# A change to a kernel

A Trainium2 kernel in raw Bass. Each change is traced through the code before it is run; then its result is given, and at the end why.

## The inputs

From the reference program:

~~~python
kernel_name = 'mk_decoder_postln_d1_seqx_r8_44c269'
~~~

The reference program's inputs, by name, type and shape:

~~~text
x: float32 [32, 64, 256]
ctx_512: float32 [32, 64, 64]
L0_attn_Wq: float32 [192, 256]
L0_attn_Wk: float32 [192, 256]
L0_attn_Wv: float32 [384, 256]
L0_attn_Wa: float32 [6, 256]
L0_attn_Wb: float32 [6, 256]
L0_attn_A_log: float32 [6]
L0_attn_dt_bias: float32 [6]
L0_attn_conv_q_w: float32 [192, 1, 4]
L0_attn_conv_k_w: float32 [192, 1, 4]
L0_attn_conv_v_w: float32 [384, 1, 4]
L0_attn_Wg: float32 [384, 256]
L0_attn_norm_w: float32 [64]
L0_attn_Wo: float32 [256, 384]
L0_xattn_q_norm_w: float32 [256]
L0_xattn_k_norm_w: float32 [64]
L0_xattn_w_out: float32 [256, 256]
L0_ffn_wa: float32 [256, 16]
L0_ffn_rg: float32 [16, 256, 128]
L0_ffn_rgb: float32 [16, 128]
L0_ffn_rw1: float32 [16, 256, 128]
L0_ffn_rb1: float32 [16, 128]
L0_ffn_rw2: float32 [16, 128, 256]
L0_ffn_rb2: float32 [16, 256]
L0_ffn_sg: float32 [2, 256, 128]
L0_ffn_sgb: float32 [2, 128]
L0_ffn_sw1: float32 [2, 256, 128]
L0_ffn_sb1: float32 [2, 128]
L0_ffn_sw2: float32 [2, 128, 256]
L0_ffn_sb2: float32 [2, 256]
~~~

## The kernel

This version passes the check below. Parts that the changes do not touch are left out, as marked.

~~~python
from contextlib import ExitStack
import numpy as np
import concourse.bass as bass
from concourse import mybir
F32 = mybir.dt.float32
BF16 = mybir.dt.bfloat16
U32 = mybir.dt.uint32
ALU = mybir.AluOpType
ACT = mybir.ActivationFunctionType
AXX = mybir.AxisListType.X
B, T, D = 32, 64, 256
NTOK = B * T
P = 128
NT = NTOK // P
KD = D // P
H, DK, DV = 6, 32, 64
HH = H // 2
KR = HH * DK
HV = H * DV
KSZ = 4
GT = 512
NG = NTOK // GT
SPG = GT // P
SEQG = GT // T
NCH = 7
ROWS = [KR] * 4 + [P] * 3
# ... lines 27 to 31 left out
E, SH, F = 16, 2, 128
NE = E + SH
NSLOT = 48
EW = 2 * KD * F + D
# ... lines 36 to 38 left out
C_ID = 0
# ... lines 40 to 52 left out
C_PRE = C_TILE + NSLOT
C_ONE = C_PRE + P
NCONST = C_ONE + P
def constants():
# ... lines 57 to 78 left out
    c[:, C_TILE:C_TILE + NSLOT] = np.arange(NSLOT)[None, :]
# ... lines 80 to 92 left out
def at(count):
    return count + HEAD
def alone(eng):
    eng.nop(nofuse=True)
# ... lines 97 to 101 left out
def build(nc, xt_d, x_d, ctx_d, consts_d, row_d, col_d, wc_d, wg_d, wo_d, wout_d, wa_d, wexp_d, bias_d, out_d):
    with ExitStack() as ctx:
# ... lines 104 to 106 left out
        def counted(engine, name):
            s = ctx.enter_context(nc.semaphore(name))
            engine_sems[engine].append(s)
            return s
# ... lines 111 to 117 left out
        bias_dr = nc.dram_tensor("bias_dr", [3, E * 2 * F + NE * D], BF16, kind="Internal").ap()
        slots_dr = nc.dram_tensor("slots_dr", [(NSLOT + 4) * P, D], F32, kind="Internal").ap()
        expert_dr = nc.dram_tensor("expert_dr", [NSLOT * P, D], F32, kind="Internal").ap()
        inverse_dr = nc.dram_tensor("inverse_dr", [B, 2, BL, 2, HH * BL], F32, kind="Internal").ap()
        BPC = (E * 2 * F + NE * D) // P
# ... lines 123 to 126 left out
        onesb = sb("onesb", P, BF16)
        negb = sb("negb", 2 * T, BF16)
        xT = sb("xT", KD * NTOK)
        xn = sb("xn", NT * D)
        arena = sb("arena", 4 * NTOK)
# ... lines 132 to 141 left out
        brow = sb("brow", E * 2 * F, BF16)
# ... lines 143 to 149 left out
        ident = consts[:, C_ID:C_ID + P]
        tmask = consts[:, C_TM:C_TM + T]
        ps = ctx.enter_context(nc.psum_tensor("ps", [P, 8, 512], F32))
        x3 = xn[:].rearrange("p (n d) -> p n d", d=D)
# ... lines 154 to 168 left out
        s_xt = [dma_sem(f"xt_in{g}") for g in range(NG)]
# ... lines 170 to 194 left out
        xs = work[:, 0:KD * GT].rearrange("p (k n) -> p k n", k=KD)
        ybuf = work[:, 1024:1024 + 4 * GT].rearrange("p (j n) -> p j n", j=4)
        vs = work[:, 3072:3072 + 3 * GT].rearrange("p (j n) -> p j n", j=3)
        sqs = work[:, 4608:4608 + 4 * GT].rearrange("p (j n) -> p j n", j=4)
        ssb = work[:, 6656:6656 + GT]
# ... lines 200 to 219 left out
        rb = arena[:, 0:HH * BL * BL].rearrange("p (h i t) -> p h i t", h=HH, i=BL)
        nb_flat = arena[:, HH * BL * BL:2 * HH * BL * BL]
# ... lines 222 to 226 left out
        def invert(eng, sem, h0, nh, tmp):
# ... lines 228 to 232 left out
            for k, t in enumerate(range(BL - 1, 0, -1)):
# ... lines 234 to 239 left out
                eng.tensor_tensor(nb[:, h0:h0 + nh, 0:t, t:BL], nb[:, h0:h0 + nh, 0:t, t:BL], prod,
                                  ALU.subtract).then_inc(sem, 1)
# ... lines 242 to 245 left out
        wsol = arena[:, 6144:6912].rearrange("p (u c) -> p u c", u=2)
        ysb = arena[:, 6912:7680].rearrange("p (u c) -> p u c", u=2)
# ... lines 248 to 284 left out
        kblk = arena[:, 0:4096].rearrange("p (u f h n) -> p u f h n", u=2, f=2, h=8)
        prob = arena[:, 4096:6144].rearrange("p (u f h k) -> p u f h k", u=2, f=2, h=8)
        probT = arena[:, 6144:8192].rearrange("p (u f c) -> p u f c", u=2, f=2)
# ... lines 288 to 300 left out
        sd2 = stats[:, 2 * NT:3 * NT]
# ... lines 302 to 323 left out
        s_sub = counted("dve", "shifted_scores_ready")
        s_exp = counted("act", "exponentials_ready")
        s_sum = counted("dve", "row_sums_step")
        s_pr = counted("dve", "probabilities_ready")
        s_pt = counted("pe", "probabilities_turned")
        s_pte = counted("act", "probabilities_turned_in_sbuf")
        s_pv = counted("pe", "softmax_outputs_ready")
        s_ove = counted("act", "softmax_outputs_in_sbuf")
        s_xp = counted("pe", "softmax_projected")
        s_xr2 = counted("dve", "second_residual_added")
# ... lines 334 to 340 stand in the diff
        s_ln2a = counted("act", "second_layernorm_deviation_ready")
        s_ln2d = counted("dve", "second_layernorm_scale_ready")
        x2T3 = xT3
        wres = vsg
# ... lines 345 to 352 stand in the diff
            return arena[:, 3072 + k * NT * E:3072 + (k + 1) * NT * E].rearrange("p (n e) -> p n e", e=E)
        elog, aff, lower, pick, pick2, spare, chosen, cum, cum2, slot = (route(k) for k in range(10))
        elog_flat = arena[:, 3072:3072 + NT * E]
        best = arena[:, 5632:5632 + 8 * NT].rearrange("p (k n) -> p k n", k=8)
        w_flat = arena[:, 5632 + 5 * NT:5632 + 7 * NT]
        byexp = arena[:, 5760:5760 + 8 * E].rearrange("p (k e) -> p k e", k=8)
        by_tile = arena[:, 6468:6468 + NSLOT * E].rearrange("p (j e) -> p j e", e=E)
        expert_f = arena[:, 7236:7236 + NSLOT]
        bn3 = arena[:, 7284:7332].rearrange("p (b t c) -> p b t c", b=2, t=4)
        mv3 = arena[:, 7332:7348].rearrange("p (b t c) -> p b t c", b=2, t=4)
        sd3 = arena[:, 7348:7356].rearrange("p (b t) -> p b t", b=2)
        ri3 = arena[:, 7356:7364].rearrange("p (b t) -> p b t", b=2)
        ob = arena[:, 0:2 * 4 * D].rearrange("p (b c) -> p b c", b=2)
        slots_i = sb("slots_i", 2 * NT, U32)
        idxs = sb("idxs", 2 * 8, U32)
        expert_i = sb("expert_i", NSLOT, U32)
        W4 = 4
        xg = work[:, 0:W4 * D].rearrange("p (v c) -> p v c", v=W4)
        xgT = work[:, 1024:1024 + W4 * D].rearrange("p (v k n) -> p v k n", v=W4, k=KD)
        geb = work[:, 2048:2048 + W4 * F].rearrange("p (v c) -> p v c", v=W4)
        yhb = work[:, 2560:2560 + W4 * F].rearrange("p (v c) -> p v c", v=W4)
        yTb = work[:, 3072:3072 + W4 * F].rearrange("p (v c) -> p v c", v=W4)
        yob = work[:, 3584:3584 + W4 * D].rearrange("p (v c) -> p v c", v=W4)
# ... lines 376 to 381 left out
        s_xg = [dma_sem(f"slot_rows_in{v}") for v in range(W4)]
        s_yout = [dma_sem(f"slot_rows_out{v}") for v in range(W4)]
# ... lines 384 to 390 left out
        s_xgt = counted("pe", "slot_rows_turned")
        s_xge = counted("act", "slot_rows_turned_in_sbuf")
        s_hh = counted("pe", "slot_hidden_ready")
        s_gg = counted("act", "slot_gate_ready")
        s_yh = counted("dve", "slot_product_ready")
        s_yt = counted("pe", "slot_product_turned")
        s_yte = counted("dve", "slot_product_turned_in_sbuf")
        s_yo = counted("pe", "slot_output_ready")
        s_yoe = counted("act", "slot_output_in_sbuf")
        s_f1 = counted("dve", "expert_rows_added")
        s_rw = dma_sem("router_weights_in")
# ... lines 402 to 408 stand in the diff
        s_ge = counted("act", "gate_branch_ready")
        s_yy = counted("dve", "hidden_product_ready")
        s_eot = counted("pe", "expert_output_tile_ready")
        s_ac = counted("dve", "expert_output_added")
        s_bn3 = counted("dve", "last_layernorm_stats_step")
        s_sd3 = counted("act", "last_layernorm_deviation_ready")
        s_ri3 = counted("dve", "last_layernorm_scale_ready")
        s_ob = counted("dve", "output_rows_ready")
        PIN = 4
        block = ctx.enter_context(nc.Block())
        @block.sync
        def _(sp):
            for v in range(W4):
                sp.sem_inc(s_yout[v], 16)
# ... lines 423 to 428 left out
            sp.dma_start(xT3[:, :, 0:GT], xt_d.rearrange("(k p) n -> p k n", k=KD)[:, :, 0:GT]).then_inc(s_xt[0], 16)
            sp.dma_start(wg3, wg_d.rearrange("(k p) c -> p k c", k=KD)).then_inc(s_wg, 16)
            sp.dma_start(wc3, wc_d.rearrange("(k p) c -> p k c", k=KD)).then_inc(s_wg, 16)
            for g in range(1, NG):
                sp.dma_start(xT3[:, :, g * GT:(g + 1) * GT],
                             xt_d.rearrange("(k p) n -> p k n", k=KD)[:, :, g * GT:(g + 1) * GT]).then_inc(s_xt[g], 16)
# ... lines 435 to 441 left out
            for j in range(NSLOT + 2):
                sp.dma_start(slots_dr[j * P:(j + 1) * P], zero[:]).then_inc(s_zero_in, 16)
# ... lines 444 to 446 left out
            sp.dma_start(brow[0:3, :], bias_dr[:, 0:E * 2 * F]).then_inc(s_brow, 16)
            with sp.Fori(0, NT // 2) as i:
# ... lines 449 to 472 left out
            with sp.Fori(0, NT // 4) as k:
# ... lines 474 to 484 left out
            with sp.Fori(0, NT // 2) as i:
# ... lines 486 to 491 left out
                                     ctx_d.rearrange("(n s k) c -> n k s c", s=2, k=T)[bass.ds(n, 1)]
                                     .rearrange("n k s c -> (n k) s c")).then_inc(s_vin[u], 16)
            sp.wait_ge(s_og, at(NT))
            sp.wait_ge(s_rsd, at(NT))
            for e in range(0, E, 4):
                sp.dma_start(wres[:, e * EW:(e + 4) * EW].rearrange("p (e c) -> p e c", e=4),
                             wexp_d[e:e + 4].rearrange("e p c -> p e c")).then_inc(s_wr, 16)
            sp.dma_start(wsh, wexp_d[E:NE].rearrange("e p c -> p e c")).then_inc(s_rw, 16)
            sp.dma_start(wab[:].rearrange("p (k e) -> p k e", k=KD),
                         wa_d.rearrange("(k p) e -> p k e", k=KD)).then_inc(s_rw, 16)
# ... lines 502 to 518 stand in the diff
                    sp.wait_ge(s_ob, at(m + 1))
                    sp.dma_start(out_d[bass.ds(m * 4 * P, 4 * P)].rearrange("(t p) d -> p t d", p=P),
                                 ob[:, b, :].rearrange("p (t d) -> p t d", t=4)).then_inc(s_out[b], 16)
# ... lines 522 to 528 stand in the diff
            pe.wait_ge(s_cst, 48)
            pe.wait_ge(s_wg, 32)
            for g in range(NG):
                pe.wait_ge(s_xt[g], 16)
            with pe.Fori(0, NG) as g:
                pe.wait_ge(s_xs, at(g + 1))
                alone(pe)
                for m in range(SPG):
                    pe.wait_ge(s_gev, at(SPG * g + m - 1))
                    alone(pe)
                    for k in range(KD):
# ... lines 540 to 542 left out
                def turn_values(j):
# ... lines 544 to 551 left out
                    for m in range(SPG):
                        mm = pe.transpose(ps[:, 6, m * P:(m + 1) * P], vs[:, j, m * P:(m + 1) * P], ident)
                    mm.then_inc(s_vtr, 1)
                for j in range(NCH):
                    pe.wait_ge(s_conv, at(bank_free(j, g)))
                    alone(pe)
                    for k in range(KD):
                        mm = pe.matmul(ps[0:ROWS[j], BANK[j], :], wc3[:, k, CH0[j]:CH0[j] + ROWS[j]],
                                       xT3[:, k, bass.ds(g * GT, GT)], start=(k == 0), stop=(k == KD - 1))
# ... lines 561 to 574 left out
                for m in range(SPG):
                    mm = pe.transpose(ps[:, 6, m * P:(m + 1) * P], ssb[:, m * P:(m + 1) * P], ident)
                mm.then_inc(s_sst, 1)
            pe.wait_ge(s_n2, at(NG))
            pe.wait_ge(s_gev, at(NT))
            pe.wait_ge(s_conv, at(NCH * NG))
            pe.wait_ge(s_idb, at(3))
            alone(pe)
            with pe.Fori(0, NT // 2) as i:
# ... lines 584 to 661 left out
            def turn_heads(i):
                for u in range(2):
# ... lines 664 to 666 left out
                    for k in range(3):
                        mm = pe.transpose(ps[:, 6 + u, k * P:(k + 1) * P], og[:, u, k * P:(k + 1) * P], ident)
# ... lines 669 to 688 left out
            with pe.Fori(0, NT // 4 - 1) as k:
# ... lines 690 to 697 left out
            def turn_keys_queries(i):
                for u in range(2):
# ... lines 700 to 702 left out
                    pe.wait_ge(s_xr2, at(n - 5))
                    alone(pe)
                    for w, src in enumerate((kx, qr)):
                        for f in range(2):
                            c = 2 * P * w + P * f
                            mm = pe.transpose(ps[:, u, c:c + P], src[:, u, f * P:(f + 1) * P], ident)
# ... lines 709 to 725 left out
            def turn_probabilities(i):
                for u in range(2):
                    n = 2 * i + u
                    for f in range(2):
# ... lines 730 to 732 left out
                        for c in range(4):
                            mm = pe.transpose(ps[:, 6 + f, c * P:(c + 1) * P],
                                              prob[:, u, f, 2 * c:2 * c + 2, :].rearrange("p h k -> p (h k)"), ident)
                        mm.then_inc(s_pt, 1)
            def attend_softmax(i, last=False):
                for u in range(2):
                    n = 2 * i + u
                    pe.wait_ge(s_vb, at(n + 1))
                    if not last:
# ... lines 742 to 763 left out
            with pe.Fori(0, NT // 2 - 2) as i:
                score(i + 1)
                turn_keys_queries(i + 2)
                turn_probabilities(i)
                attend_softmax(i)
                project_softmax(i)
            score(NT // 2 - 1)
            turn_probabilities(NT // 2 - 2)
            attend_softmax(NT // 2 - 2, last=True)
            project_softmax(NT // 2 - 2)
            turn_probabilities(NT // 2 - 1)
# ... lines 775 to 799 stand in the diff
                        pe.wait_ge(s_yy, at(SH * (g - 1) + e + 1))
                    for w in range(2):
                        for c in range(KD):
                            o = w * KD * F + c * F
                            mm = pe.matmul(ps[:, 2 * w + e, :], wsh[:, e, o:o + F], x2T3[:, c, g * GT:(g + 1) * GT],
                                           start=(c == 0), stop=(c == KD - 1))
                    mm.then_inc(s_h, 1)
            def shared_outputs(g):
                pe.wait_ge(s_yy, at(SH * (g + 1)))
                for t in range(SPG):
                    if g > 0:
                        pe.wait_ge(s_ac, at(SPG * (g - 1) + t + 1))
                    o = ps[:, 4 + t, 0:D]
                    for e in range(SH):
                        pe.matmul(o, onesb[0:3, :], brow2[0:3, (E + e) * D:(E + e + 1) * D], start=(e == 0), stop=False)
                    for e in range(SH):
# ... lines 816 to 824 stand in the diff
            pe.matmul(ps[:, 7, 0:NT * E], consts[:, C_ONE:C_ONE + P], chosen.rearrange("p n e -> p (n e)"),
                      start=True, stop=True).then_inc(s_pre, 1)
            shared_hidden(1)
            pe.wait_ge(s_slots, at(1))
            for g in range(NG):
                shared_outputs(g)
                if g + 2 < NG:
                    shared_hidden(g + 2)
            pe.wait_ge(s_ac, at(NT))
            pe.wait_ge(s_yy, at(SH * NG))
# ... lines 835 to 856 stand in the diff
                    for k in range(KD):
# ... lines 858 to 876 stand in the diff
            act.wait_ge(s_cst, 48)
            with act.Fori(0, NG) as g:
                def first_tap(j):
                    act.wait_ge(s_proj, at(NCH * g + j + 1))
                    act.wait_ge(s_silu, at(bank_free(j, g)))
                    act.activation(ybuf[0:ROWS[j], BANK[j], :], ps[0:ROWS[j], BANK[j], :], ACT.Copy,
                                   scale=taps[0:ROWS[j], j, KSZ - 1:KSZ]).then_inc(s_tap0, 1)
                def silu(j):
                    act.wait_ge(s_conv, at(NCH * g + j + 1))
                    if j < 4:
                        dst = arena[0:KR, bass.ds(g * GT + j * NTOK, GT)]
# ... lines 888 to 891 left out
                for m in range(SPG):
                    n = SPG * g + m
                    act.wait_ge(s_gmm, at(n + 1))
                    act.activation(sg[:, bass.ds(n * HV, HV)], ps[:, 4 + m % 2, 0:HV], ACT.Silu)
                    act.activation(ab[:, bass.ds(n * 2 * H, 2 * H)], ps[:, 4 + m % 2, HV:NGATE],
                                   ACT.Copy).then_inc(s_gev, 1)
# ... lines 898 to 904 left out
                act.activation(ssb, ps[:, 7, :], ACT.Copy).then_inc(s_ssev, 1)
                for j in range(3):
                    act.wait_ge(s_vtr, at(3 * g + j + 1))
                    act.activation(
                        vt[:, bass.ds(SPG * HV * g, SPG * HV)].rearrange("p (m c) -> p m c", m=SPG)[:, :, j * P:(j + 1) * P],
                        ps[:, 6, :].rearrange("p (m c) -> p m c", m=SPG), ACT.Copy).then_inc(s_vev, 1)
            a_t, b_t = tab(T_A), tab(T_B)
            act.wait_ge(s_gd, at(2))
            act.activation(a_t, a_t, ACT.Exp, scale=-1.0).then_inc(s_gk, 1)
            act.activation(b_t, ab3[:, :, H:2 * H], ACT.Exp, scale=-1.0).then_inc(s_gk, 1)
            act.activation(rowp[:, R_ALOG:R_ALOG + H], rowp[:, R_ALOG:R_ALOG + H], ACT.Exp).then_inc(s_gk, 1)
# ... lines 916 to 920 left out
            act.activation(tab(T_RQ).rearrange("p (n h) -> p n h", h=H), n23[:, :, 0:H],
                           ACT.Sqrt, scale=float(DK)).then_inc(s_gk, 1)
            with act.Fori(0, NT // 2) as i:
                for u in range(2):
                    n = 2 * i + u
                    act.wait_ge(s_kmm, at(n - 1))
                    for f in range(2):
                        ins = act.activation(kst[0:KR, u, f, :], arena[0:KR, bass.ds(n * P + (2 + f) * NTOK, P)], ACT.Copy)
# ... lines 929 to 931 left out
                    act.activation(est[:, u].rearrange("p h t -> p (h t)"), ps[:, u, 0:H * T], ACT.Exp).then_inc(s_e, 1)
            act.wait_ge(s_zero, at(2))
            act.wait_ge(s_kd, at(2))
            act.activation(rk, rk, ACT.Sqrt, bias=eps, scale=1.0 / CKV).then_inc(s_ka, 1)
            act.wait_ge(s_zero, at(3))
            def keep_solves(i):
                for u in range(2):
# ... lines 939 to 941 left out
                    act.activation(wsol[:, u, :], ps[:, u, 0:HV], ACT.Copy).then_inc(s_w, 1)
            def keep_coupling(i):
                for u in range(2):
# ... lines 945 to 947 left out
                    act.activation(ysb[:, u, :], ps[:, 2 + u, 0:HV], ACT.Copy).then_inc(s_y, 1)
            def head_roots(i):
                for u in range(2):
                    n = 2 * i + u
                    act.wait_ge(s_ms, at(n + 1))
                    act.activation(ms[:, u, :], ms[:, u, :], ACT.Sqrt, bias=eps, scale=1.0 / DV).then_inc(s_rms, 1)
            def keep_heads(i):
                for u in range(2):
# ... lines 956 to 958 left out
                    act.activation(ogT[:, u].rearrange("p k n -> p (k n)"), ps[:, 6 + u, 0:3 * P], ACT.Copy).then_inc(s_ote, 1)
# ... lines 960 to 967 left out
            with act.Fori(0, NT // 2 - 1) as i:
# ... lines 969 to 977 left out
            act.activation(rq_tab, rq_tab, ACT.Sqrt, bias=eps16, scale=float(HD)).then_inc(s_rqa, 1)
            def keep_keys_queries(i):
                for u in range(2):
# ... lines 981 to 984 left out
                    act.activation(kqT[:, u].rearrange("p w f n -> p (w f n)"), ps[:, u, :], ACT.Copy).then_inc(s_kqe, 1)
            def exponentials(i):
                for u in range(2):
                    n = 2 * i + u
                    for f in range(2):
                        act.wait_ge(s_sub, at(2 * n + f + 1))
                        alone(act)
                        act.activation(prob[:, u, f], prob[:, u, f], ACT.Exp,
                                       scale=rq_tab[:, bass.ds(n, 1)]).then_inc(s_exp, 1)
            def keep_probabilities(i):
                for u in range(2):
                    n = 2 * i + u
                    for f in range(2):
                        act.wait_ge(s_pt, at(2 * n + f + 1))
                        act.wait_ge(s_pv, at(n - 1))
                        act.activation(probT[:, u, f, :], ps[:, 6 + f, :], ACT.Copy).then_inc(s_pte, 1)
            def keep_attended(i):
                for u in range(2):
# ... lines 1003 to 1005 left out
                    act.activation(oT[:, u].rearrange("p f n -> p (f n)"), ps[:, u, 0:D], ACT.Copy).then_inc(s_ove, 1)
            def spread_keys(i):
                for u in range(2):
# ... lines 1009 to 1011 left out
                    act.activation(kx[:, u, :].rearrange("p (g r c) -> p g r c", g=NKV, r=4),
                                   over(krope[:, bass.ds(n * CKV, CKV)].rearrange("p (g c) -> p g c", g=NKV), 2, 4),
                                   ACT.Copy).then_inc(s_kx, 1)
# ... lines 1015 to 1019 left out
            keep_keys_queries(1)
            with act.Fori(0, NT // 2 - 2) as i:
                spread_keys(i + 2)
                keep_keys_queries(i + 2)
                keep_probabilities(i)
                exponentials(i + 1)
                keep_attended(i)
            keep_probabilities(NT // 2 - 2)
            exponentials(NT // 2 - 1)
            keep_attended(NT // 2 - 2)
            keep_probabilities(NT // 2 - 1)
# ... lines 1031 to 1054 stand in the diff
                if 1 <= g < NG - 1:
                    stage_rows(g + 1)
                for e in range(SH):
                    m = SH * g + e
                    act.wait_ge(s_h, at(m + 1))
                    if g > 0:
# ... lines 1061 to 1082 stand in the diff
                    act.wait_ge(s_bn3, at(8 * (m + 1)))
                    act.wait_ge(s_ri3, at(m - 1))
                    act.activation(sd3[:, b, :], mv3[:, b, :, 1], ACT.Sqrt, bias=eps).then_inc(s_sd3, 1)
        @block.vector
        def _(dve):
            start_counts(dve, "dve")
            dve.wait_ge(s_cst, 48)
            dve.memset(zero[:], 0.0).then_inc(s_bs, 1)
            dve.memset(onesb[:], 1.0).then_inc(s_idb, 1)
            dve.tensor_copy(idb[:], ident).then_inc(s_idb, 1)
            dve.tensor_copy(negb[:], consts[:, C_NEG:C_NEG + 2 * T]).then_inc(s_idb, 1)
            dve.wait_ge(s_brow, 16)
            for k in range(3):
                if k > 0:
                    dve.wait_ge(s_bs, at(2 * k))
                    dve.tensor_tensor(bsp[:, k * BPC:(k + 1) * BPC], bsp[:, (k - 1) * BPC:k * BPC],
                                      bsb[:, (k - 1) * BPC:k * BPC], ALU.subtract).then_inc(s_bs, 1)
                    dve.wait_ge(s_bs, at(2 * k + 1))
                dve.tensor_copy(bsb[:, k * BPC:(k + 1) * BPC], bsp[:, k * BPC:(k + 1) * BPC]).then_inc(s_bs, 1)
            with dve.Fori(0, NG) as g:
# ... lines 1103 to 1115 left out
                for f in range(2):
                    ins = dve.tensor_copy(
                        n2[:, bass.ds(SPG * 2 * H * g, SPG * 2 * H)].rearrange(
                            "p (m q f h) -> p m q f h", m=SPG, q=2, f=2)[:, :, :, f, :],
                        ps[:, 6, :].rearrange("p (m q f c) -> p m q f c", m=SPG, q=2, f=2)[:, :, :, f, 0:HH])
# ... lines 1121 to 1130 left out
            dve.wait_ge(s_n2, at(NG))
# ... lines 1132 to 1145 left out
            with dve.Fori(0, NT // 2) as i:
                for u in range(2):
                    n = 2 * i + u
                    dve.wait_ge(s_kmm, at(n - 1))
                    for f in range(2):
                        ins = dve.tensor_tensor(blk[0:KR, u, f, 1], over(arena[0:KR, bass.ds(n * P + f * NTOK, P)], 1, HH),
# ... lines 1152 to 1180 left out
            def finish_solution(i):
                for u in range(2):
                    n = 2 * i + u
                    dve.wait_ge(s_z, at(n + 1))
                    dve.tensor_tensor(wsol[:, u, :], wsol[:, u, :], ps[:, 4 + u, 0:HV], ALU.subtract).then_inc(s_w2, 1)
# ... lines 1186 to 1205 left out
            def add_residual(i):
                for u in range(2):
# ... lines 1208 to 1210 left out
                    dve.tensor_tensor(xr[:, u, :], ps[:, u, 0:D], xn[:, bass.ds(n * D, D)], ALU.add).then_inc(s_xr, 1)
# ... lines 1212 to 1220 left out
            def norm_rows(i):
                for u in range(2):
# ... lines 1223 to 1226 left out
                    dve.tensor_scalar(xn[:, bass.ds(n * D, D)], xr[:, u, :], mv[:, u, 0:1], rsd[:, u, :],
                                      ALU.subtract, ALU.mult).then_inc(s_x1, 1)
# ... lines 1229 to 1234 left out
            with dve.Fori(0, NT // 2 - 1) as i:
# ... lines 1236 to 1247 left out
            def shift_scores(i):
                for u in range(2):
                    n = 2 * i + u
                    for f in range(2):
# ... lines 1252 to 1256 left out
                        dve.tensor_tensor(prob[:, u, f], sc, over(mxs[:, u, f], 2, T), ALU.subtract).then_inc(s_sub, 1)
# ... lines 1258 to 1269 left out
            def add_softmax(i):
                for u in range(2):
# ... lines 1272 to 1274 left out
                    row = xn[:, bass.ds(n * D, D)]
                    dve.tensor_tensor(row, ps[:, u, D:2 * D], row, ALU.add).then_inc(s_xr2, 1)
                    dve.wait_ge(s_xr2, at(n + 1))
                    alone(dve)
                    dve.bn_stats(bn2[:, u, :], row).then_inc(s_bn2, 1)
# ... lines 1280 to 1282 left out
                    dve.wait_ge(s_bn2, at(2 * n + 2))
                    alone(dve)
                    dve.tensor_copy(mv2_flat[:, bass.ds(2 * n, 2)], mv2s[:, u, :]).then_inc(s_mv2, 1)
            shift_scores(0)
            with dve.Fori(0, NT // 2 - 1) as i:
                normalise(i)
                shift_scores(i + 1)
                add_softmax(i)
            normalise(NT // 2 - 1)
            add_softmax(NT // 2 - 1)
# ... lines 1293 to 1316 stand in the diff
            for k, sel in enumerate((pick, pick2)):
                routed(dve.tensor_reduce(best[:, k], left, AXX, ALU.max))
                routed(dve.tensor_tensor(lower, left, over(best[:, k], 2, E), ALU.is_lt))
                routed(dve.scalar_tensor_tensor(lower, lower, 64.0, iota, ALU.mult, ALU.add))
                routed(dve.tensor_reduce(best[:, 2], lower, AXX, ALU.min))
                routed(dve.tensor_tensor(sel, iota, over(best[:, 2], 2, E), ALU.is_equal))
                if k == 0:
                    routed(dve.scalar_tensor_tensor(spare, sel, -4.0, left, ALU.mult, ALU.add))
                    left = spare
            dve.tensor_tensor(chosen, pick, pick2, ALU.add).then_inc(s_mask, 1)
            def shared_products(g):
                for e in range(SH):
                    m = SH * g + e
                    dve.wait_ge(s_ge, at(m + 1))
                    if g > 0:
                        dve.wait_ge(s_eot, at(SPG * g))
                    dve.scalar_tensor_tensor(ybf[:, e, :], ps[:, 2 + e, :], colp[:, E + e + W_B1:E + e + W_B1 + 1],
                                             hbuf[:, e, :], ALU.add, ALU.mult).then_inc(s_yy, 1)
            def shared_sums(g):
                dve.wait_ge(s_xst, at(g + 1))
                for t in range(SPG):
                    n = SPG * g + t
                    dve.wait_ge(s_eot, at(n + 1))
                    row = xn[:, n * D:(n + 1) * D]
                    dve.scalar_tensor_tensor(row, row, 2.0, ps[:, 4 + t, 0:D], ALU.mult, ALU.add).then_inc(s_ac, 1)
            shared_products(0)
            dve.wait_ge(s_pre, at(1))
            routed(dve.tensor_copy(slot, ps[:, 6, 0:NT * E].rearrange("p (n e) -> p n e", e=E)))
            routed(dve.tensor_copy(cum, ps[:, 7, 0:NT * E].rearrange("p (n e) -> p n e", e=E)))
            routed(dve.tensor_tensor(slot, slot, cum, ALU.subtract))
# ... lines 1347 to 1355 left out
            routed(dve.tensor_tensor(spare, over(upto[:, NT - 1], 2, NT), over(consts[:, C_K128:C_K128 + NT], 1, E), ALU.is_gt))
            routed(dve.tensor_reduce(byexp[:, 0], spare, AXX, ALU.add))
            routed(dve.tensor_copy(byexp[:, 1], byexp[:, 0]))
            last = running_sum(byexp[:, 1], byexp[:, 2], E)
            routed(dve.tensor_tensor(byexp[:, 3], last, byexp[:, 0], ALU.subtract))
            routed(dve.tensor_scalar(byexp[:, 3], byexp[:, 3], float(P), None, ALU.mult))
            routed(dve.tensor_tensor(slot, slot, over(byexp[:, 3], 1, NT), ALU.add))
            for k, sel in enumerate((pick, pick2)):
                routed(dve.tensor_tensor(lower, sel, slot, ALU.mult))
                routed(dve.tensor_reduce(best[:, 3 + k], lower, AXX, ALU.add))
                routed(dve.tensor_copy(slots_i[:].rearrange("p (n k) -> p n k", k=2)[:, :, k], best[:, 3 + k]))
            routed(dve.tensor_tensor(by_tile, over(last, 1, NSLOT), over(consts[:, C_TILE:C_TILE + NSLOT], 2, E), ALU.is_le))
            routed(dve.tensor_reduce(expert_f, by_tile, AXX, ALU.add))
            routed(dve.tensor_scalar(expert_f, expert_f, float(E - 1), None, ALU.min))
            dve.tensor_copy(expert_i[:], expert_f).then_inc(s_slots, 1)
            routed(dve.tensor_tensor(best[:, 3], best[:, 0], best[:, 1], ALU.add))
# ... lines 1372 to 1393 stand in the diff
                for t in range(4):
                    n = 4 * m + t
                    row = xn[:, bass.ds(n * D, D)]
                    for k in range(2):
                        if k > 0:
                            dve.wait_ge(s_f1, at(2 * n + 1))
                        dve.scalar_tensor_tensor(row, got[:, b, 2 * t + k, :], w_flat[:, bass.ds(n + k * NT, 1)], row,
                                                 ALU.mult, ALU.add).then_inc(s_f1, 1)
                for t in range(4):
                    n = 4 * m + t
                    dve.wait_ge(s_f1, at(2 * n + 2))
                    alone(dve)
                    dve.bn_stats(bn3[:, b, t], xn[:, bass.ds(n * D, D)]).then_inc(s_bn3, 1)
# ... lines 1407 to 1411 left out
            def norm_last(i, b):
# ... lines 1413 to 1417 left out
                for t in range(4):
                    n = 4 * m + t
                    ins = dve.tensor_scalar(ob[:, b, t * D:(t + 1) * D], xn[:, bass.ds(n * D, D)], mv3[:, b, t, 0:1],
                                            ri3[:, b, t:t + 1], ALU.subtract, ALU.mult)
                ins.then_inc(s_ob, 1)
            with dve.Fori(0, NT // 8) as i:
# ... lines 1424 to 1428 left out
        def _(pool):
            start_counts(pool, "pool")
            pool.wait_ge(s_cst, 48)
            for g in range(NG):
# ... lines 1433 to 1436 left out
            for b in range(2):
                pool.dma_start(slots_dr[(NSLOT + 2 + b) * P:(NSLOT + 3 + b) * P], zero[:]).then_inc(s_scat[b], 16)
            with pool.Fori(0, NG) as g:
                pool.wait_ge(s_gmm, at(SPG * g))
                pool.tensor_copy(xs, xT3[:, :, bass.ds(g * GT, GT)]).then_inc(s_xs, 1)
                for j in range(4):
                    pool.wait_ge(s_silu, at(NCH * g + j + 1))
                    pool.wait_ge(s_ss, at(g))
                    src = arena[0:KR, bass.ds(g * GT + j * NTOK, GT)]
                    pool.tensor_tensor(sqs[0:KR, j, :], src, src, ALU.mult).then_inc(s_sq, 1)
            pool.wait_ge(s_gd, at(9))
            pool.wait_ge(s_ss, at(NG))
            with pool.Fori(0, NT // 2) as i:
                for u in range(2):
# ... lines 1451 to 1455 left out
                    for f in range(2):
                        ins = pool.tensor_tensor(blk[0:KR, u, f, 0],
                                                 over(arena[0:KR, bass.ds(n * P + (2 + f) * NTOK, P)], 1, HH),
# ... lines 1459 to 1510 left out
            with pool.Fori(0, NT // 2 - 1) as i:
# ... lines 1512 to 1518 left out
            def rotate_queries(i):
                for u in range(2):
# ... lines 1521 to 1523 left out
                    row = xn[:, bass.ds(n * D, D)]
                    pool.tensor_tensor(qt1[:, u, :], row, rope_q[0], ALU.mult)
                    for z in range(2):
                        ins = pool.tensor_tensor(qt2[:, u, :].rearrange(halves, h=NH, z=2)[:, :, z],
                                                 row.rearrange(halves, h=NH, z=2)[:, :, 1 - z],
# ... lines 1529 to 1554 left out
            with pool.Fori(0, NT // 2 - 1) as i:
# ... lines 1556 to 1560 left out
            pool.wait_ge(s_zero_in, 16 * (NSLOT + 2))
            with pool.Fori(0, NT // 8) as i:
                for b in range(2):
# ... lines 1564 to 1568 left out
                    for c in range(8):
                        pool.indirect_dma_start(
                            out=slots_dr, out_offset=bass.IndirectOffsetOnAxis(ap=idxs[:, 8 * b + c:8 * b + c + 1], axis=0),
                            in_=xst[:, b, c // 2 * D:(c // 2 + 1) * D], in_offset=None).then_inc(s_scat[b], 16)
            for v in range(W4):
                pool.wait_ge(s_yout[v], 16 * (NSLOT // W4) + 16)
            pool.wait_ge(s_yo, at(NSLOT))
            with pool.Fori(0, NT // 8) as i:
# ... lines 1577 to 1587 left out
def kernel(**inputs):
# ... lines 1589 to 1592 left out
    x = _np.ascontiguousarray(a["x"]).reshape(NTOK, D)
# ... lines 1594 to 1602 left out
    row = cat([a["L0_attn_A_log"], a["L0_attn_dt_bias"], a["L0_xattn_q_norm_w"], a["L0_xattn_k_norm_w"]])
# ... lines 1604 to 1606 left out
    lay = lambda w: w.reshape(-1, KD, P, F).transpose(0, 2, 1, 3).reshape(-1, P, KD * F)
    pair = lambda u, w: cat([u.reshape(-1, KD, P, F), w.reshape(-1, KD, P, F)], axis=3).transpose(0, 2, 1, 3).reshape(-1, P, 2 * KD * F)
    arrays = {
        "xt": x.T, "x": x, "ctx": a["ctx_512"].reshape(NTOK, CKV), "consts": constants(),
        "row": row.reshape(NROW), "col": col,
        "wc": cat([wq, wk, wv]).T, "wg": cat([a["L0_attn_Wg"], a["L0_attn_Wa"], a["L0_attn_Wb"]]).T,
        "wo": a["L0_attn_Wo"].T, "wout": a["L0_xattn_w_out"].T, "wa": a["L0_ffn_wa"],
        "wexp": cat([cat([pair(g[0:E], w1[0:E]), w2[0:E]], axis=2), cat([lay(g[E:NE]), lay(w1[E:NE]), w2[E:NE]], axis=2)]),
        "bias": cat([cat([a["L0_ffn_rgb"], a["L0_ffn_rb1"]], axis=1).reshape(-1), a["L0_ffn_rb2"].reshape(-1),
                     a["L0_ffn_sb2"].reshape(-1)]).reshape(P, (E * 2 * F + NE * D) // P),
# ... lines 1617 to 1619 left out
    for name in arrays:
        arrays[name] = _np.ascontiguousarray(arrays[name], dtype=_np.float32)
        args.append(nc.dram_tensor(name + "_dram", arrays[name].shape, F32, kind="ExternalInput").ap())
    out = nc.dram_tensor("out_dram", (NTOK, D), F32, kind="ExternalOutput").ap()
# ... lines 1624 to 1626 left out
~~~

## The check

Each version is built for the chip and then run in the instruction-level simulator with its race detector on. The run must end, and the outputs must be finite and agree with the reference within bounds. A version can fail by a data race, a semaphore race, a deadlock, NaN or inf, wrong values, a read of memory that it has not written, or a refusal by the build. The simulator fills memory that was never written with NaN and refuses most reads of bytes that still belong to an earlier tile.

## Change 1, to the kernel above

~~~diff
--- before.py
+++ after.py
@@ -334,7 +334,6 @@
         mv2s = work[:, 4460:4464].rearrange("p (u c) -> p u c", u=2)
         mv2_flat = stats[:, 0:2 * NT]
         s_mv2 = counted("dve", "second_layernorm_stats_kept")
-        s_x2c = counted("dve", "second_layernorm_rows_kept")
         s_bn2 = counted("dve", "second_layernorm_stats_step")
         s_rqa = counted("act", "query_scale_act_step")
         s_rqd = counted("dve", "query_scale_ready")
@@ -345,8 +344,7 @@
         wsh = work[:, 7768:7768 + SH * EW].rearrange("p (u c) -> p u c", u=SH)
         hbuf = arena[:, 0:2 * GT].rearrange("p (u c) -> p u c", u=2)
         ybf = arena[:, 1024:1024 + 2 * GT].rearrange("p (u c) -> p u c", u=2)
-        x2s = arena[:, 2048:2048 + 2 * D].rearrange("p (u c) -> p u c", u=2)
-        x2Ts = arena[:, 2560:2560 + 2 * D].rearrange("p (u k n) -> p u k n", u=2, k=KD)
+        logitT = arena[0:E, 0:NTOK]
         wab = sb("wab", KD * E)
         brow2 = work[:, 4608:4608 + NE * D // 2].bitcast(BF16)
         def route(k):
@@ -402,7 +400,9 @@
         s_x2 = counted("dve", "second_layernorm_done")
         s_x2t = counted("pe", "tokens_turned")
         s_x2e = counted("act", "tokens_turned_in_sbuf")
-        s_lg = counted("pe", "router_logits_ready")
+        s_lg = counted("pe", "router_logits_by_expert_ready")
+        s_lt = counted("act", "router_logits_by_expert_in_sbuf")
+        s_lgt = counted("pe", "router_logits_turned")
         s_el = counted("act", "router_exponentials_ready")
         s_rt = counted("dve", "routing_step")
         s_h = counted("pe", "hidden_ready")
@@ -502,17 +502,22 @@
             sp.dma_start(brow2[0:3, :], bias_dr[:, E * 2 * F:]).then_inc(s_rw, 16)
             for b in range(2):
                 sp.wait_ge(s_scat[b], 16 + 16 * NT)
-            for v in range(W4):
-                sp.dma_start(xg[:, v, :], slots_dr[v * P:(v + 1) * P]).then_inc(s_xg[v], 16)
-            with sp.Fori(0, NSLOT // W4) as i:
+            def load_rows(i):
                 for v in range(W4):
-                    j = W4 * i + v
-                    sp.wait_ge(s_xgt, at(j + 1))
-                    sp.dma_start(xg[:, v, :], slots_dr[bass.ds((j + W4) * P, P)]).then_inc(s_xg[v], 16)
+                    sp.wait_ge(s_xgt, at(W4 * (i - 1) + v + 1))
+                    sp.dma_start(xg[:, v, :], slots_dr[bass.ds((W4 * i + v) * P, P)]).then_inc(s_xg[v], 16)
+            def store_rows(i):
                 for v in range(W4):
                     j = W4 * i + v
                     sp.wait_ge(s_yoe, at(j + 1))
                     sp.dma_start(expert_dr[bass.ds(j * P, P)], yob[:, v, :]).then_inc(s_yout[v], 16)
+            load_rows(0)
+            load_rows(1)
+            with sp.Fori(0, NSLOT // W4 - 2) as i:
+                load_rows(i + 2)
+                store_rows(i)
+            store_rows(NSLOT // W4 - 2)
+            store_rows(NSLOT // W4 - 1)
             with sp.Fori(0, NT // 8) as i:
                 for b in range(2):
                     m = 2 * i + b
@@ -522,7 +527,7 @@
             for b in range(2):
                 sp.wait_ge(s_out[b], 16 * (NT // 8) + 16)
             for v in range(W4):
-                sp.wait_ge(s_xg[v], 16 * (NSLOT // W4 + 1))
+                sp.wait_ge(s_yout[v], 16 * (NSLOT // W4) + 16)
         @block.tensor
         def _(pe):
             start_counts(pe, "pe")
@@ -775,25 +780,30 @@
             attend_softmax(NT // 2 - 1, last=True)
             project_softmax(NT // 2 - 1)
             pe.wait_ge(s_rw, 48)
-            with pe.Fori(0, NT // 2) as i:
-                for u in range(2):
-                    n = 2 * i + u
-                    pe.wait_ge(s_x2, at(n + 1))
-                    pe.wait_ge(s_xr2, at(NT))
-                    pe.wait_ge(s_x2e, at(n - 1))
-                    alone(pe)
+            for g in range(NG + 2):
+                if g < NG:
+                    for t in range(SPG):
+                        n = SPG * g + t
+                        pe.wait_ge(s_x2, at(n + 1))
+                        if g > 0:
+                            pe.wait_ge(s_x2e, at(n - SPG + 1))
+                        for k in range(KD):
+                            mm = pe.transpose(ps[:, t, k * P:(k + 1) * P], xn[:, n * D + k * P:n * D + (k + 1) * P], ident)
+                        mm.then_inc(s_x2t, 1)
+                if 1 <= g <= NG:
+                    pe.wait_ge(s_x2e, at(SPG * g))
+                    if g > 2:
+                        pe.wait_ge(s_lt, at(g - 2))
                     for k in range(KD):
-                        mm = pe.transpose(ps[:, u, k * P:(k + 1) * P], x2s[:, u, k * P:(k + 1) * P], ident)
-                    mm.then_inc(s_x2t, 1)
-                for u in range(2):
-                    n = 2 * i + u
-                    pe.wait_ge(s_x2e, at(n + 1))
-                    pe.wait_ge(s_el, at(n - 1))
-                    alone(pe)
-                    for k in range(KD):
-                        mm = pe.matmul(ps[:, 2 + u, 0:E], x2Ts[:, u, k, :], wab[:, k * E:(k + 1) * E],
+                        mm = pe.matmul(ps[0:E, 4 + g % 2, :], wab[:, k * E:(k + 1) * E], x2T3[:, k, (g - 1) * GT:g * GT],
                                        start=(k == 0), stop=(k == KD - 1))
                     mm.then_inc(s_lg, 1)
+                if g >= 2:
+                    pe.wait_ge(s_lt, at(g - 1))
+                    for t in range(SPG):
+                        n = SPG * (g - 2) + t
+                        mm = pe.transpose(ps[:, 6, n * E:(n + 1) * E], logitT[:, n * P:(n + 1) * P], ident[0:E, 0:E])
+                    mm.then_inc(s_lgt, 1)
             def shared_hidden(g):
                 for e in range(SH):
                     if g > 0:
@@ -816,9 +826,8 @@
                         mm = pe.matmul(o, ybf[:, e, t * P:(t + 1) * P], wsh[:, e, 2 * KD * F:EW],
                                        start=False, stop=(e == SH - 1))
                     mm.then_inc(s_eot, 1)
-            pe.wait_ge(s_el, at(NT))
-            pe.wait_ge(s_x2e, at(NT))
             shared_hidden(0)
+            pe.wait_ge(s_el, at(1))
             pe.wait_ge(s_mask, at(1))
             pe.matmul(ps[:, 6, 0:NT * E], consts[:, C_PRE:C_PRE + P], chosen.rearrange("p n e -> p (n e)"),
                       start=True, stop=True)
@@ -835,22 +844,20 @@
             pe.wait_ge(s_wr, 64)
             pe.wait_ge(s_brow, 48)
             pe.wait_ge(s_slots, at(1))
-            with pe.Fori(0, NSLOT // W4) as i:
+            def turn_rows(i):
                 for v in range(W4):
-                    j = W4 * i + v
                     pe.wait_ge(s_xg[v], 16 * (i + 1))
-                    pe.wait_ge(s_yte, at(j - W4 + 1))
+                    pe.wait_ge(s_yoe, at(W4 * (i - 2) + v + 1))
                     alone(pe)
                     for k in range(KD):
                         mm = pe.transpose(ps[:, 2 * v, k * P:(k + 1) * P], xg[:, v, k * P:(k + 1) * P], ident)
                     mm.then_inc(s_xgt, 1)
-                which = []
+            def hidden(i):
                 for v in range(W4):
                     j = W4 * i + v
                     e = pe.value_load(expert_i[0:1, bass.ds(j, 1)], min_val=0, max_val=E - 1)
-                    which.append(e)
                     pe.wait_ge(s_xge, at(j + 1))
-                    pe.wait_ge(s_yoe, at(j - W4 + 1))
+                    pe.wait_ge(s_yte, at(j - W4 + 1))
                     alone(pe)
                     h = ps[:, 2 * v + 1, 0:2 * F]
                     pe.matmul(h, onesb[0:3, :], brow[0:3, bass.ds(e * (2 * F), 2 * F)], start=True, stop=False)
@@ -858,19 +865,33 @@
                         mm = pe.matmul(h, xgT[:, v, k, :],
                                        wres[:, bass.ds(e * EW + k * 2 * F, 2 * F)], start=False, stop=(k == KD - 1))
                     mm.then_inc(s_hh, 1)
+            def turn_products(i):
                 for v in range(W4):
                     j = W4 * i + v
                     pe.wait_ge(s_yh, at(j + 1))
                     alone(pe)
-                    pe.transpose(ps[:, 2 * v, 2 * P:3 * P], yhb[:, v, :], ident).then_inc(s_yt, 1)
+                    pe.transpose(ps[:, 2 * v + 1, 0:P], yhb[:, v, :], ident).then_inc(s_yt, 1)
+            def outputs(i, last=False):
                 for v in range(W4):
                     j = W4 * i + v
+                    e = pe.value_load(expert_i[0:1, bass.ds(j, 1)], min_val=0, max_val=E - 1)
                     pe.wait_ge(s_yte, at(j + 1))
-                    alone(pe)
-                    o = ps[:, 2 * v + 1, D:2 * D]
-                    pe.matmul(o, onesb[0:3, :], brow2[0:3, bass.ds(which[v] * D, D)], start=True, stop=False)
-                    pe.matmul(o, yTb[:, v, :], wres[:, bass.ds(which[v] * EW + 2 * KD * F, D)],
+                    if not last:
+                        pe.wait_ge(s_xge, at(j + W4 + 1))
+                    alone(pe)
+                    o = ps[:, 2 * v, 0:D]
+                    pe.matmul(o, onesb[0:3, :], brow2[0:3, bass.ds(e * D, D)], start=True, stop=False)
+                    pe.matmul(o, yTb[:, v, :], wres[:, bass.ds(e * EW + 2 * KD * F, D)],
                               start=False, stop=True).then_inc(s_yo, 1)
+            turn_rows(0)
+            hidden(0)
+            with pe.Fori(0, NSLOT // W4 - 1) as i:
+                turn_rows(i + 1)
+                turn_products(i)
+                outputs(i)
+                hidden(i + 1)
+            turn_products(NSLOT // W4 - 1)
+            outputs(NSLOT // W4 - 1, last=True)
         @block.scalar
         def _(act):
             start_counts(act, "act")
@@ -1031,24 +1052,23 @@
             keep_attended(NT // 2 - 1)
             act.wait_ge(s_mv2, at(NT))
             act.activation(sd2, mv2[:, :, 1], ACT.Sqrt, bias=eps).then_inc(s_ln2a, 1)
-            with act.Fori(0, NT // 2) as i:
-                for u in range(2):
-                    n = 2 * i + u
-                    act.wait_ge(s_x2t, at(n + 1))
-                    act.wait_ge(s_lg, at(n - 1))
-                    src = ps[:, u, 0:D].rearrange("p (k n) -> p k n", k=KD)
-                    act.activation(x2Ts[:, u], src, ACT.Copy)
-                    act.activation(x2T3[:, :, bass.ds(n * P, P)], src, ACT.Copy).then_inc(s_x2e, 1)
-                for u in range(2):
-                    n = 2 * i + u
-                    act.wait_ge(s_lg, at(n + 1))
-                    alone(act)
-                    act.activation(elog_flat[:, bass.ds(n * E, E)], ps[:, 2 + u, 0:E], ACT.Exp, scale=-1.0).then_inc(s_el, 1)
+            for g in range(NG + 1):
+                if g < NG:
+                    for t in range(SPG):
+                        n = SPG * g + t
+                        act.wait_ge(s_x2t, at(n + 1))
+                        act.activation(x2T3[:, :, n * P:(n + 1) * P], ps[:, t, 0:D].rearrange("p (k n) -> p k n", k=KD),
+                                       ACT.Copy).then_inc(s_x2e, 1)
+                if g > 0:
+                    act.wait_ge(s_lg, at(g))
+                    act.activation(logitT[:, (g - 1) * GT:g * GT], ps[0:E, 4 + g % 2, :], ACT.Copy).then_inc(s_lt, 1)
+            act.wait_ge(s_lgt, at(NG))
+            act.activation(elog_flat, ps[:, 6, 0:NT * E], ACT.Exp, scale=-1.0).then_inc(s_el, 1)
             def stage_rows(m):
                 if m >= 2:
                     act.wait_ge(s_scat[m % 2], 128 * (m // 2) + 16)
                 act.activation(xst[:, m % 2, :], xn[:, m * 4 * D:(m + 1) * 4 * D], ACT.Copy).then_inc(s_xst, 1)
-            act.wait_ge(s_x2c, at(NT))
+            act.wait_ge(s_x2, at(NT))
             stage_rows(0)
             stage_rows(1)
             for g in range(NG):
@@ -1061,22 +1081,31 @@
                         act.wait_ge(s_yy, at(m - 1))
                     act.activation(hbuf[:, e, :], ps[:, e, :], ACT.Gelu,
                                    bias=colp[:, E + e + W_GB:E + e + W_GB + 1]).then_inc(s_ge, 1)
-            with act.Fori(0, NSLOT // W4) as i:
+            def keep_rows(i):
                 for v in range(W4):
                     j = W4 * i + v
                     act.wait_ge(s_xgt, at(j + 1))
                     act.wait_ge(s_hh, at(j - W4 + 1))
                     act.activation(xgT[:, v].rearrange("p k n -> p (k n)"), ps[:, 2 * v, 0:D], ACT.Copy).then_inc(s_xge, 1)
+            def gates(i):
                 for v in range(W4):
                     j = W4 * i + v
                     act.wait_ge(s_hh, at(j + 1))
                     act.wait_ge(s_yh, at(j - W4 + 1))
                     act.activation(geb[:, v, :], ps[:, 2 * v + 1, 0:F], ACT.Gelu).then_inc(s_gg, 1)
+            def keep_outputs(i):
                 for v in range(W4):
                     j = W4 * i + v
                     act.wait_ge(s_yo, at(j + 1))
                     act.wait_ge(s_yout[v], 16 * i + 16)
-                    act.activation(yob[:, v, :], ps[:, 2 * v + 1, D:2 * D], ACT.Copy).then_inc(s_yoe, 1)
+                    act.activation(yob[:, v, :], ps[:, 2 * v, 0:D], ACT.Copy).then_inc(s_yoe, 1)
+            keep_rows(0)
+            gates(0)
+            with act.Fori(0, NSLOT // W4 - 1) as i:
+                keep_rows(i + 1)
+                keep_outputs(i)
+                gates(i + 1)
+            keep_outputs(NSLOT // W4 - 1)
             with act.Fori(0, NT // 8) as i:
                 for b in range(2):
                     m = 2 * i + b
@@ -1293,24 +1322,17 @@
             dve.wait_ge(s_ln2a, at(1))
             dve.reciprocal(sd2, sd2).then_inc(s_ln2d, 1)
             dve.wait_ge(s_ln2d, at(1))
-            with dve.Fori(0, NT // 2) as i:
-                for u in range(2):
-                    n = 2 * i + u
-                    row = xn[:, bass.ds(n * D, D)]
-                    dve.wait_ge(s_x2t, at(n - 1))
-                    dve.wait_ge(s_x2c, at(n - 1))
-                    dve.tensor_scalar(x2s[:, u, :], row, mv2_flat[:, bass.ds(2 * n, 1)], sd2[:, bass.ds(n, 1)],
-                                      ALU.subtract, ALU.mult).then_inc(s_x2, 1)
-                    dve.wait_ge(s_x2, at(n + 1))
-                    alone(dve)
-                    dve.tensor_copy(row, x2s[:, u, :]).then_inc(s_x2c, 1)
+            for n in range(NT):
+                row = xn[:, n * D:(n + 1) * D]
+                dve.tensor_scalar(row, row, mv2_flat[:, 2 * n:2 * n + 1], sd2[:, n:n + 1],
+                                  ALU.subtract, ALU.mult).then_inc(s_x2, 1)
             steps = [0]
             def routed(ins):
                 ins.then_inc(s_rt, 1)
                 steps[0] += 1
                 dve.wait_ge(s_rt, at(steps[0]))
             iota = over(consts[:, C_IOTA:C_IOTA + E], 1, NT)
-            dve.wait_ge(s_el, at(NT))
+            dve.wait_ge(s_el, at(1))
             routed(dve.tensor_scalar(aff, elog, 1.0, None, ALU.add))
             routed(dve.reciprocal(aff, aff))
             left = aff
@@ -1372,22 +1394,28 @@
             routed(dve.reciprocal(best[:, 4], best[:, 3]))
             for k in range(2):
                 routed(dve.tensor_tensor(best[:, 5 + k], best[:, k], best[:, 4], ALU.mult))
-            dve.wait_ge(s_x2c, at(NT))
+            dve.wait_ge(s_x2t, at(NT))
             for g in range(NG):
                 shared_sums(g)
                 if g + 1 < NG:
                     shared_products(g + 1)
-            with dve.Fori(0, NSLOT // W4) as i:
+            def products(i):
                 for v in range(W4):
                     j = W4 * i + v
                     dve.wait_ge(s_gg, at(j + 1))
                     dve.wait_ge(s_yt, at(j - W4 + 1))
                     dve.tensor_tensor(yhb[:, v, :], ps[:, 2 * v + 1, F:2 * F], geb[:, v, :], ALU.mult).then_inc(s_yh, 1)
+            def keep_products(i):
                 for v in range(W4):
                     j = W4 * i + v
                     dve.wait_ge(s_yt, at(j + 1))
                     dve.wait_ge(s_yo, at(j - W4 + 1))
-                    dve.tensor_copy(yTb[:, v, :], ps[:, 2 * v, 2 * P:3 * P]).then_inc(s_yte, 1)
+                    dve.tensor_copy(yTb[:, v, :], ps[:, 2 * v + 1, 0:P]).then_inc(s_yte, 1)
+            products(0)
+            with dve.Fori(0, NSLOT // W4 - 1) as i:
+                keep_products(i)
+                products(i + 1)
+            keep_products(NSLOT // W4 - 1)
             def weigh_rows(i, b):
                 m = 2 * i + b
                 dve.wait_ge(s_got[b], 128 * (i + 1))
~~~

### Trace

**1. Hunks in order.**
- `s_x2c` is removed.
- `x2s` and `x2Ts` are removed; `logitT = arena[0:E, 0:NTOK]` is added (16 partitions, columns 0..2047).
- `s_lt` (act) and `s_lgt` (pe) are added; `s_lg` now counts per group.
- SP: `load_rows` and `store_rows` are pipelined; the final wait moves from `s_xg` to `s_yout`.
- PE router: unrolled over g, with banks 0..3 (transposes), 4/5 (logits) and 6 (turned logits). `pe.wait_ge(s_xr2, at(NT))` is dropped.
- PE: the waits `s_el at(NT)` and `s_x2e at(NT)` are dropped before `shared_hidden(0)`; `s_el at(1)` is added after it.
- PE experts: bank 2v holds turned rows and outputs; bank 2v+1 holds hidden values and turned products.
- ACT router copies and one Exp; `stage_rows` is gated by `s_x2`.
- ACT expert loop reordered.
- DVE layernorm done in place on `xn`; `s_el at(1)`.
- DVE: `s_x2t at(NT)`; expert loop reordered.

**2. In-place layernorm and the dropped `s_xr2` wait.** `s_x2` follows `s_ln2d`, `s_ln2a` and `s_mv2 at(NT)`. That last increment comes after `dve.wait_ge(s_xr2, at(n + 1))` for n = 15. So the first transpose, gated by `s_x2 at(1)`, follows every earlier reader of banks 0/1. The later overwrite of `xn` in `shared_sums` is held by `s_x2t at(16)` and `s_xst`.

**3. Router counts (NG = 4, SPG = 4).**
- Transposes: n = 4 reuses bank 0 after `s_x2e at(1)`; n = 15 reuses bank 3 after `at(12)`, which is the copy of n = 11.
- Logits: g = 1 uses bank 5 and waits for `s_x2e` 4; g = 2 uses bank 4 and waits for 8; g = 3 uses bank 5 with `s_lt at(1)`; g = 4 uses bank 4 with `s_lt at(2)` and `s_x2e` 16.
- ACT reads bank `4 + g % 2` after `s_lg at(g)`, the same bank.
- Bank 6 transposes for g = 2..5 wait for `s_lt at(g - 1)`, and `s_lgt` reaches 4 = NG.
- Cycle test: ACT at g = 1 needs `s_x2t` 5..8 and then `s_lg` 1. PE issues them in that order. No cycle forms.

**4. Operand legality.** The logit matmul has stationary [128, 16], moving [128, 512] and output [16, 512] fp32, exactly one bank. The transpose takes [16, 128] with `ident[0:16, 0:16]` and gives [128, 16] fp32. All operands start at partition 0. Bank 6 columns 0..255 are all written before the Exp. `wab` is covered by `s_rw` 48.

**5. `logitT` aliases `hbuf` (arena 0..1023) and `ybf` (1024..2047).**
- Its first write follows `s_mv2 at(NT)` on ACT, so the older tenant `kblk` is finished with.
- Its last readers are the PE transposes counted by `s_lgt`. ACT waits for `s_lgt at(4)` before any Gelu into `hbuf`.
- The `ybf` write on DVE follows `s_el at(1)`, which follows `s_lgt`.
- Both overlaps are ordered by semaphores.

**6. `shared_hidden(0)` without its two waits.** Are banks 0..3 free? PE already passed `s_x2e at(16)` at g = 4, which also covers the `x2T3` reads. The prefix matmul into bank 6 waits for `s_el at(1)`. Banks 4/5 are reused in `shared_outputs` after `s_lt at(4)` at g = 5.

**7. SP loop (12 groups of 4 slots, 10 trips).**
- `load_rows(0)` waits for `s_xgt at(-3..0)`, the lowest offset the old code also used on `s_yte` (`j - W4 + 1`).
- `load_rows(1)` waits for `at(1..4)`. Loads run 0..11 and stores 0..11.
- `s_yout` ends at 16 + 192 = 208, matching the final wait.
- `load_rows(i+2)` needs `turn_rows(i+1)`, which needs `s_yoe` of trip i−1. That needs store i−2, which is issued earlier. No cycle forms.

**8. The new wait in `turn_rows`.** The line is `pe.wait_ge(s_yoe, at(W4 * (i - 2) + v + 1))`.
- `turn_rows(0)` waits for `at(-7..-4)`. `HEAD` and `start_counts` are left out. Whether that value is legal is not shown; it gates nothing real.
- `turn_rows(1)` waits for `at(-3..0)`. Bank 2v was last read by `keep_rows(0)`, and `hidden(0)` waited for `s_xge at(j + 1)` on that read, so this trip is ordered.
- `turn_rows(2)` runs in loop trip i = 1 and waits for `s_yoe at(v + 1)`, that is `keep_outputs(0)`.

**9. Tenants of bank 2v, columns 0..255, in PE order.** The sequence is `turn_rows(1)`, `outputs(0)`, `turn_rows(2)`, `outputs(1)`, `turn_rows(3)`.
- Before `turn_rows(2)` the bank holds `outputs(0)`, read by `keep_outputs(0)`. That read gives `s_yoe at(v + 1)`, exactly the value of step 8.
- Before `turn_rows(3)` the bank holds `outputs(1)`. The wait is `at(4 + v + 1)`, which is `keep_outputs(1)`.
- Last, `turn_rows(11)` waits for `at(36 + v + 1)`, trip 9, and `outputs(9)` is its predecessor.
- The offset of −2 is right.

**10. `outputs(i)`.** It overwrites `turn_rows(i+1)` and waits for `s_xge at(j + 5)`, the `keep_rows(i+1)` read. For the last call (i = 11), the bank holds `outputs(10)`, written in loop trip 10 after `turn_rows(11)`. Its reader is `keep_outputs(10)`, and `last=True` leaves only `s_yte at(j + 1)`. Is that enough?
- `s_yte` for (11, v) follows `s_yt` (11, v), then `s_yh` (11, v), then `s_gg` (11, v), which is `gates(11)`.
- On ACT, trip 10 runs `keep_rows(11)`, `keep_outputs(10)`, `gates(11)`.
- The Trainium skill, "PSUM — Partial Sum Buffer", states that the ScalarE queue is strict FIFO, so `gates(11)` comes behind all four reads of `keep_outputs(10)`. This chain orders the write after the read.

**11. Bank 2v+1.**
- `hidden(i+1)` waits for `s_yte at(4i + v + 1)`, the `keep_products(i)` read.
- `turn_products(i)` waits for `s_yh at(j + 1)`, which follows `s_gg`. So both the ACT read of columns 0..127 and the DVE read of 128..255 are done.
- ACT and DVE never overlap on the bank, since `products` waits for `s_gg` and the next `gates` waits for `s_hh`.
- Each group opens with `start=True` and no other group interleaves in that bank.

**12. SBUF buffers and cycles.**
- `xgT` is guarded by `s_hh at(j - 3)`, `geb` by `s_yh`, `yhb` by `s_yt`, `yTb` by `s_yo` and `yob` by `s_yout`.
- Trip 0: `turn_rows(1)`, then `keep_rows(1)` (`s_hh` 1..4 met), `turn_products(0)`, `keep_products(0)`, `outputs(0)`, `keep_outputs(0)`, `hidden(1)`, `gates(1)`, `products(1)`. Every wait is met by earlier work.
- Each counter totals 48.

**13. Registers and semaphores.** `value_load` is now traced in four places of four loads each, 16 against the former 4. The Trainium skill does not say how many registers the PE sequencer offers or when they are freed. The semaphore count grows by one.

**14. Weighing.** No race, cycle or index error follows from the printed lines. The riskiest new access is `outputs(11, last=True)` writing bank 2v. It is closed by `pe.wait_ge(s_yte, at(j + 1))` through `gates(11)` standing behind `keep_outputs(10)` on ACT. The open items are the value of `at(-7)` and the register count, both a possible build refusal that rests on unseen lines. The version is expected to pass.

Verdict before the run: it passes the check (chance of passing: 62 in 100).

### Result

The version passed the check.

## Why change 1 passed

A near version failed with a data race:

~~~text
PsumBankConflict: PSUM bank conflict (core 0): Activation READ(ps) and the earlier PE WRITE(ps) both use PSUM bank 0, partitions 0-31, and nothing orders them: the earlier instruction is PE instruction #2079 and engine Activation is only synchronized with PE instructions through #2072.
Prior Instruction I-2306 :  PE Matmult out=[dt.float32@ps_set+256:[[4096, 128], [1, 128]]] in=[dt.float32@consts_set:[[893, 128], [1, 128]], dt.float32@work_set+2560:[[12288, 128], [1, 128]]] start_tensor_calc=True stop_tensor_calc=True is_transpose=True tile_size=(128, 128) tile_position=(0, 0)  update:S[slot_product_turned]++1
[cut]
~~~

From that version to this one:

~~~diff
--- before.py
+++ after.py
@@ -848,4 +848,5 @@
                 for v in range(W4):
                     pe.wait_ge(s_xg[v], 16 * (i + 1))
+                    pe.wait_ge(s_yoe, at(W4 * (i - 2) + v + 1))
                     alone(pe)
                     for k in range(KD):
@@ -857,4 +858,5 @@
                     e = pe.value_load(expert_i[0:1, bass.ds(j, 1)], min_val=0, max_val=E - 1)
                     pe.wait_ge(s_xge, at(j + 1))
+                    pe.wait_ge(s_yte, at(j - W4 + 1))
                     alone(pe)
                     h = ps[:, 2 * v + 1, 0:2 * F]
@@ -868,15 +870,15 @@
                     j = W4 * i + v
                     pe.wait_ge(s_yh, at(j + 1))
-                    pe.wait_ge(s_yte, at(j - W4 + 1))
-                    alone(pe)
-                    pe.transpose(ps[:, 2 * v, 2 * P:3 * P], yhb[:, v, :], ident).then_inc(s_yt, 1)
-            def outputs(i):
+                    alone(pe)
+                    pe.transpose(ps[:, 2 * v + 1, 0:P], yhb[:, v, :], ident).then_inc(s_yt, 1)
+            def outputs(i, last=False):
                 for v in range(W4):
                     j = W4 * i + v
                     e = pe.value_load(expert_i[0:1, bass.ds(j, 1)], min_val=0, max_val=E - 1)
                     pe.wait_ge(s_yte, at(j + 1))
-                    pe.wait_ge(s_yoe, at(j - W4 + 1))
-                    alone(pe)
-                    o = ps[:, 2 * v + 1, D:2 * D]
+                    if not last:
+                        pe.wait_ge(s_xge, at(j + W4 + 1))
+                    alone(pe)
+                    o = ps[:, 2 * v, 0:D]
                     pe.matmul(o, onesb[0:3, :], brow2[0:3, bass.ds(e * D, D)], start=True, stop=False)
                     pe.matmul(o, yTb[:, v, :], wres[:, bass.ds(e * EW + 2 * KD * F, D)],
@@ -890,5 +892,5 @@
                 hidden(i + 1)
             turn_products(NSLOT // W4 - 1)
-            outputs(NSLOT // W4 - 1)
+            outputs(NSLOT // W4 - 1, last=True)
         @block.scalar
         def _(act):
@@ -1097,5 +1099,5 @@
                     act.wait_ge(s_yo, at(j + 1))
                     act.wait_ge(s_yout[v], 16 * i + 16)
-                    act.activation(yob[:, v, :], ps[:, 2 * v + 1, D:2 * D], ACT.Copy).then_inc(s_yoe, 1)
+                    act.activation(yob[:, v, :], ps[:, 2 * v, 0:D], ACT.Copy).then_inc(s_yoe, 1)
             keep_rows(0)
             gates(0)
@@ -1409,5 +1411,5 @@
                     dve.wait_ge(s_yt, at(j + 1))
                     dve.wait_ge(s_yo, at(j - W4 + 1))
-                    dve.tensor_copy(yTb[:, v, :], ps[:, 2 * v, 2 * P:3 * P]).then_inc(s_yte, 1)
+                    dve.tensor_copy(yTb[:, v, :], ps[:, 2 * v + 1, 0:P]).then_inc(s_yte, 1)
             products(0)
             with dve.Fori(0, NSLOT // W4 - 1) as i:
~~~

The weak place was the reordered expert loop, where PE runs `turn_rows(i + 1)`, `turn_products(i)`, `outputs(i)` while ACT is still reading the turned rows in bank 2v.

The near version kept the product transpose at `ps[:, 2 * v, 2 * P:3 * P]`. The message names that write: offset 256 of bank 0, `slot_product_turned`, PE instruction #2079, with Activation synchronized only through #2072. The message is cut before naming the Activation read, but in that version's expert loop the only ACT read of bank 2v is `keep_rows` on `ps[:, 2 * v, 0:D]`, here `keep_rows(i + 1)`. That read waits for `s_xgt` and `s_hh`, while the transpose waited for `s_yh` and `s_yte`. No wait linked the two.

The columns, 0..255 and 256..383, are disjoint, but the Trainium skill, "PSUM — Partial Sum Buffer", states that two engines on one bank and quadrant collide even at different addresses. The message applies the same rule.

The kernel before the change had that transpose too. There `s_yh` followed `s_hh`, which followed `s_xge` for the same slot, so the read was finished.

This version moves the transpose to `ps[:, 2 * v + 1, 0:P]`, where `pe.wait_ge(s_yh, at(j + 1))` covers both readers. The write that now follows `turn_rows(i + 1)` in bank 2v is `outputs(i)`, held by `pe.wait_ge(s_xge, at(j + W4 + 1))`. The chip is not run.

The trace in hindsight. Steps 9 to 11 decided it: they listed the tenants of banks 2v and 2v+1 in PE order and matched each overwrite to the wait on its last reader. Steps 7 and 8 rested on left-out lines (`HEAD`, `start_counts`), and step 13 left the register count open. The pass settles both: `at(-7)` and the 16 `value_load` calls build and run. Step 14 named `outputs(11, last=True)` as the riskiest access; the near version failed elsewhere, at the product transpose, which step 11 had closed. The trace named no fault.

To carry over. When a loop is software-pipelined so that a stage of trip i+1 comes between two stages of trip i, list every access to each PSUM bank, not each column range, in the new order. Check that each PE write waits for the other engine's read that the old order covered only through a chain of semaphores.
